# A change to a kernel

A Trainium2 kernel in raw Bass. Each change is traced through the code before it is run; then its result is given, and at the end why.

## The inputs

From the reference program:

~~~python
kernel_name = 'mk_dlrm_tower_d1_rec_r8_6693c5'
~~~

The reference program's inputs, by name, type and shape:

~~~text
r_dense_t: float32 [512, 256]
ids: int32 [512, 26]
tbl_0: float32 [12500, 64]
tbl_1: float32 [1000, 64]
tbl_2: float32 [12500, 64]
tbl_3: float32 [1000, 64]
tbl_4: float32 [1000, 64]
tbl_5: float32 [1000, 64]
tbl_6: float32 [12500, 64]
tbl_7: float32 [125000, 64]
tbl_8: float32 [1250, 64]
tbl_9: float32 [125000, 64]
tbl_10: float32 [125000, 64]
tbl_11: float32 [1250, 64]
tbl_12: float32 [12500, 64]
tbl_13: float32 [1250, 64]
tbl_14: float32 [12500, 64]
tbl_15: float32 [1000, 64]
tbl_16: float32 [1250, 64]
tbl_17: float32 [1250, 64]
tbl_18: float32 [1250, 64]
tbl_19: float32 [12500, 64]
tbl_20: float32 [1250, 64]
tbl_21: float32 [1250, 64]
tbl_22: float32 [1250, 64]
tbl_23: float32 [12500, 64]
tbl_24: float32 [12500, 64]
tbl_25: float32 [1250, 64]
W_top1: float32 [768, 512]
b_top1: float32 [512]
W_top2: float32 [512, 256]
b_top2: float32 [256]
W_top3: float32 [256, 1]
L0_rec_Wd: float32 [128, 256]
L0_rec_gd: float32 [128]
L0_rec_bd: float32 [128]
L0_rec_Ws: float32 [128, 64]
L0_rec_gs: float32 [128]
L0_rec_bs: float32 [128]
L0_rec_Wsi: float32 [32, 26]
L0_rec_gsi: float32 [32]
L0_rec_bsi: float32 [32]
L0_rec_Wl: float32 [512, 528]
L0_rec_gl: float32 [512]
L0_rec_bl: float32 [512]
~~~

## The kernel

This version passes the check below.

~~~python
from contextlib import ExitStack
import numpy as np
import concourse.bass as bass
from concourse import mybir
F32 = mybir.dt.float32
BF16 = mybir.dt.bfloat16
I32 = mybir.dt.int32
U32 = mybir.dt.uint32
ALU = mybir.AluOpType
ACT = mybir.ActivationFunctionType
AX = mybir.AxisListType
P = 128
BATCH, NT, D = 512, 26, 64
DENSE, E, PROJ = 256, 128, 32
MAXD, KEEP = 512, 384
F1, F2 = 512, 256
EPS = 1e-5
GROUPS = BATCH // P
HALF = P // 2
CHUNKS = HALF * NT // P
UNITS = 4
UB = HALF // UNITS
UNIT_CHUNKS = [range(0, 4), range(4, 7), range(7, 10), range(10, 13)]
COLS = PROJ + 2
SQ = PROJ // 8
SLOTS = PROJ // 4 + 1
LAST = SLOTS - 1
PAIR_SLOTS = [*range(SQ), LAST]
WS = len(PAIR_SLOTS)
SUMS = PROJ + COLS
NPAIR = (PROJ + 1) * PROJ // 2
PCH = 5
ZK, DK = KEEP // P, DENSE // P
MT1, MT2 = F1 // P, F2 // P
OT = MAXD // P
def a_pieces():
    out, off = [], 0
    for k in range(UNITS):
        unit = []
        for c in range(CHUNKS):
            lo = max(UB * k, (P * c) // NT)
            hi = min(UB * k + UB - 1, (P * c + P - 1) // NT)
            if lo <= hi:
                unit.append((c, lo, hi, off))
                off += hi - lo + 1
        out.append(unit)
    return out, off
PIECES, AB = a_pieces()
COL = {}
NCOL = 0
for _name, _n in (("wsT", E), ("ident", P), ("blk", P), ("eps", 1), ("gsr", E), ("gd", 1), ("bd", 1), ("gl", ZK),
                  ("bl", ZK), ("b1", MT1), ("b2", MT2), ("w3", MT2), ("grow", WS), ("gcol", WS), ("gI", PCH),
                  ("gJ", PCH), ("hI", PCH), ("hJ", PCH), ("one_row", 1), ("moved", SQ), ("own", AB),
                  ("wrow", CHUNKS * PROJ)):
    COL[_name] = (NCOL, NCOL + _n)
    NCOL += _n
PARTS = 3
BCOL = {}
NBCOL = 0
for _name, _n in (("bs", E), ("pick_bs", PARTS), ("pick_ws", PARTS), ("wsi", PROJ * NT)):
    BCOL[_name] = (NBCOL, NBCOL + _n)
    NBCOL += _n
def program(nc, t, out):
    ctx = ExitStack()
    with ctx:
        def sb(name, shape, dt=F32):
            return ctx.enter_context(nc.sbuf_tensor(name, shape, dt))
        def bank(name, shape):
            return ctx.enter_context(nc.psum_tensor(name, shape, F32))
        def sem(name):
            return ctx.enter_context(nc.semaphore(name))
        ids = sb("ids", [P, (GROUPS + 2) * 2 * CHUNKS], I32)
        cols = sb("cols", [P, NCOL])
        bcols = sb("bcols", [PARTS * PARTS, NBCOL])
        wdT = sb("wdT", [P, DK, E])
        denT = sb("denT", [P, DK, BATCH])
        w1d = sb("w1d", [P, DK, F1])
        w1z = sb("w1z", [P, ZK, F1])
        wf = sb("wf", [P, WS, MAXD])
        wlT = sb("wlT", [P, PCH, MAXD])
        ce = sb("ce", [P, 3, PCH, SUMS])
        w2 = sb("w2", [P, MT1, F2])
        loads = dict(ids=ids, cols=cols, late_cols=cols, bcols=bcols, wdT=wdT, denT=denT, w1d=w1d, w1z=w1z, wf=wf, wlT=wlT, ce=ce, w2=w2)
        early = COL["gsr"][0]
        first_loads = [("ids", [slice(None)]), ("cols", [slice(0, early)]), ("wdT", [slice(None)]), ("denT", [0, 1]),
                       ("late_cols", [slice(early, NCOL)]), ("w1d", [0, 1]), ("bcols", [slice(None)])]
        later_loads = [("ce", range(3)), ("wlT", range(PCH)), ("wf", range(WS)), ("w1z", range(ZK)),
                       ("w2", [slice(0, 2), slice(2, 4)])]
        count = {name: 16 * len(parts) for name, parts in first_loads + later_loads}
        def of(name):
            return cols[:, COL[name][0]:COL[name][1]]
        def col(name, i=0, p0=0, p1=P):
            return cols[p0:p1, COL[name][0] + i:COL[name][0] + i + 1]
        def bof(name):
            return bcols[:, BCOL[name][0]:BCOL[name][1]]
        ident = of("ident")
        base = ids[:, (GROUPS + 1) * 2 * CHUNKS:(GROUPS + 2) * 2 * CHUNKS]
        idx = sb("idx", [P, 2, 2 * CHUNKS], I32)
        mean = sb("mean", [P, 8])
        wsc = sb("wsc", [P, E])
        wse = sb("wse", [P, 2 * D])
        form = sb("form", [P, P])
        ypad = sb("ypad", [P, 2, E])
        nmean = sb("nmean", [P, CHUNKS])
        wcen = sb("wcen", [P, CHUNKS, PROJ])
        wbd = sb("wbd", [P, AB, PROJ])
        wdc = sb("wdc", [P, DK, E])
        jcol = sb("jcol", [P, PROJ])
        R9 = PARTS * PARTS
        whole = sb("whole", [R9, E + PROJ])
        split = sb("split", [R9, PARTS, E + PROJ], BF16)
        rest = sb("rest", [R9, 2, E + PROJ])
        bmean = sb("bmean", [R9, 2])
        bias_l = sb("bias_l", [P, E], BF16)
        picked = sb("picked", [R9, PROJ], BF16)
        bias_r = sb("bias_r", [P, UB, PROJ], BF16)
        xsq = sb("xsq", [P, GROUPS, E])
        xvar = sb("xvar", [P, GROUPS])
        xstd = sb("xstd", [P, GROUPS])
        xinv = sb("xinv", [P, GROUPS])
        xn = sb("xn", [P, GROUPS, E])
        xt = sb("xt", [P, BATCH])
        xone = sb("xone", [P, BATCH])
        dd = sb("dd", [P, MT1, BATCH])
        cm = sb("cm", [P, PCH, SUMS])
        cg = sb("cg", [P, 3, PCH])
        gg = sb("gg", [P, WS])
        fsum = sb("fsum", [P, WS])
        fmean = sb("fmean", [P, WS])
        emb = sb("emb", [P, CHUNKS, 2, D])
        embT = sb("embT", [P, 4, P])
        prod = sb("prod", [P, 4, P])
        var1 = sb("var1", [P, 8])
        std1 = sb("std1", [P, 8])
        inv1 = sb("inv1", [P, 8])
        embr = sb("embr", [P, CHUNKS, 2, D])
        aT = sb("aT", [P, UB * PROJ])
        sq = [sb(f"sq{h}", [P, UB * PROJ]) for h in range(2)]
        var2 = [sb(f"var2{h}", [P, UB]) for h in range(2)]
        std2 = [sb(f"std2{h}", [P, UB]) for h in range(2)]
        inv2 = [sb(f"inv2{h}", [P, UB]) for h in range(2)]
        u = [[sb(f"u{k}{h}", [P, UB, COLS]) for h in range(2)] for k in range(2)]
        zt = sb("zt", [P, SLOTS, P])
        zsq = sb("zsq", [P, MAXD])
        varz = sb("varz", [P, 1])
        stdz = sb("stdz", [P, 1])
        invz = sb("invz", [P, 1])
        zn = sb("zn", [P, KEEP])
        zT = sb("zT", [P, ZK, P])
        h1s = sb("h1s", [P, MT1, P])
        h1 = sb("h1", [P, MT1, P])
        h2 = sb("h2", [P, MT2, P])
        yrow = sb("yrow", [1, BATCH])
        first_root = sb("first_root", [P, 1])
        b_tr = bank("b_tr", [P, 4, P])
        b_t = bank("b_t", [P, 4, P])
        b_a = bank("b_a", [P, 512])
        b_y = [bank(f"b_y{h}", [P, UB * PROJ]) for h in range(2)]
        b_z = bank("b_z", [P, 2, 512])
        b_f = bank("b_f", [P, OT, P])
        dd_banks = [b_y[0][:], b_y[1][:], b_z[:, 0, :], b_z[:, 1, :]]
        bf = b_f[:].rearrange("p a b -> p (a b)")
        loaded = {n: sem(f"loaded_{n}") for n in count}
        gathered = [sem(f"gathered_{c}") for c in range(CHUNKS)]
        idx_ready = sem("idx_ready")
        chunk_free = sem("chunk_free")
        set_up = sem("set_up")
        wsc_ready = sem("wsc_ready")
        wsc_turned = sem("wsc_turned")
        wse_ready = sem("wse_ready")
        square_done = sem("square_done")
        form_ready = sem("form_ready")
        wdc_ready = sem("wdc_ready")
        dense_done = sem("dense_done")
        xvar_ready = sem("xvar_ready")
        xstd_ready = sem("xstd_ready")
        xn_ready = sem("xn_ready")
        x_turned = sem("x_turned")
        xt_ready = sem("xt_ready")
        tiles_cleared = sem("tiles_cleared")
        tiles_set = sem("tiles_set")
        xsum_done = sem("xsum_done")
        xone_ready = sem("xone_ready")
        wbd_ready = sem("wbd_ready")
        ypad_ready = sem("ypad_ready")
        u_ones = sem("u_ones")
        cm_ready = sem("cm_ready")
        bs_placed = sem("bs_placed")
        bias_ready = sem("bias_ready")
        sum_rows_done = sem("sum_rows_done")
        sum_rows_ready = sem("sum_rows_ready")
        wf_ready = sem("wf_ready")
        wf_scaled = sem("wf_scaled")
        fmean_ready = sem("fmean_ready")
        gg_ready = sem("gg_ready")
        dd_done = sem("dd_done")
        dd_ready = sem("dd_ready")
        emb_turned = sem("emb_turned")
        embT_ready = sem("embT_ready")
        form_done = sem("form_done")
        prod_ready = sem("prod_ready")
        sum1_ready = sem("sum1_ready")
        var1_ready = sem("var1_ready")
        std1_ready = sem("std1_ready")
        inv1_ready = sem("inv1_ready")
        embr_ready = sem("embr_ready")
        a_done = sem("a_done")
        aT_ready = sem("aT_ready")
        y_done = sem("y_done")
        sq_ready = sem("sq_ready")
        var2_ready = sem("var2_ready")
        std2_ready = sem("std2_ready")
        inv2_ready = sem("inv2_ready")
        u_ready = sem("u_ready")
        gram_done = sem("gram_done")
        zt_ready = sem("zt_ready")
        zt_x_ready = sem("zt_x_ready")
        pairs_done = sem("pairs_done")
        zt_seen = sem("zt_seen")
        zt_moved = sem("zt_moved")
        move_seen = sem("move_seen")
        zt_packed = sem("zt_packed")
        varz_ready = sem("varz_ready")
        stdz_ready = sem("stdz_ready")
        invz_ready = sem("invz_ready")
        zn_ready = sem("zn_ready")
        z_turned = sem("z_turned")
        zT_ready = sem("zT_ready")
        h1_summed = sem("h1_summed")
        h1_done = sem("h1_done")
        h1_ready = sem("h1_ready")
        h2_done = sem("h2_done")
        h2_ready = sem("h2_ready")
        out_done = sem("out_done")
        yrow_ready = sem("yrow_ready")
        stored = sem("stored")
        block = ctx.enter_context(nc.Block())
        def wait(eng, s, value):
            if not isinstance(value, int) or value > 0:
                eng.wait_ge(s, value)
        def upto(s, k):
            return UNITS * s + k + 1
        def walk(eng, slot, after_first=None):
            for k in range(UNITS):
                slot(0, k, True, False)
            if after_first:
                after_first()
            with eng.Fori(1, GROUPS) as s:
                for k in range(UNITS):
                    slot(s, k, True, True)
            for k in range(UNITS):
                slot(GROUPS, k, False, True)
        def earlier(s, k, back, cur, prev):
            return (s, k - back, cur) if k >= back else (s - 1, k - back + UNITS, prev)
        def gram_copy(k, h, r):
            q = 32 * (2 * (k % 2) + h)
            n = SLOTS if r < COLS - PROJ else SLOTS - 1
            b0 = HALF * h + UB * k
            src = b_z[q:q + PROJ, :, 0:8 * COLS].rearrange("p t (g c) -> p t g c", c=COLS)[:, :, :, r:r + 4 * (n - 1) + 1:4]
            dst = zt[32 * r:32 * r + PROJ, 0:n, b0:b0 + UB].rearrange("p s (t g) -> p t g s", t=2)
            return dst, src
        @block.sync
        def _(sp):
            for n, parts in first_loads:
                for part in parts:
                    src = t["cols" if n == "late_cols" else n]
                    sp.dma_start(loads[n][:, part], src[:, part]).then_inc(loaded[n], 16)
            later = [(n, part) for n, parts in later_loads for part in parts]
            for i, (n, part) in enumerate(later):
                if i % 2 == 0:
                    sp.wait_ge(gathered[i // 2], 32)
                sp.dma_start(loads[n][:, part], t[n][:, part]).then_inc(loaded[n], 16)
            sp.wait_ge(yrow_ready, GROUPS + 1)
            sp.dma_start(out.rearrange("b o -> o b"), yrow[0:1, :]).then_inc(stored, 16)
            sp.wait_ge(stored, 16)
        @block.gpsimd
        def _(pool):
            SPLIT = 7
            NI = 2 * CHUNKS
            for tile in (ypad[:], bias_l[:], bias_r[:], jcol[:], zt[:, LAST, :]):
                nc.gpsimd.memset(tile, 0.0).then_inc(tiles_cleared, 1)
            pool.wait_ge(tiles_cleared, 5)
            nc.gpsimd.memset(jcol[:, 0:1], 1.0).then_inc(tiles_set, 1)
            nc.gpsimd.memset(yrow[:], 0.0).then_inc(yrow_ready, 1)
            for k in range(2):
                for h in range(2):
                    nc.gpsimd.memset(u[k][h][:, :, PROJ + 1], 1.0).then_inc(tiles_set, 1)
            pool.wait_ge(loaded["ids"], count["ids"])
            def index(s, late, count):
                lo, hi = (0, 2 * SPLIT) if not late else (2 * SPLIT, NI)
                at = bass.ds(s * NI + lo, hi - lo) if not isinstance(s, int) else slice(s * NI + lo, s * NI + hi)
                nc.gpsimd.tensor_tensor(idx[:, late, lo:hi], ids[:, at], base[:, lo:hi], ALU.add).then_inc(idx_ready, 1)
                pool.wait_ge(idx_ready, count)
            def gather(s, chunks, late):
                for c in chunks:
                    k = next(k for k in range(UNITS) if c in UNIT_CHUNKS[k])
                    if not isinstance(s, int):
                        pool.wait_ge(embr_ready, upto(s - 1, k))
                        pool.sem_inc(chunk_free, 1)
                    for h in range(2):
                        nc.gpsimd.indirect_dma_start(
                            emb[:, c, h, :], None, t["table"],
                            bass.IndirectOffsetOnAxis(ap=idx[:, late, 2 * c + h:2 * c + h + 1].bitcast(U32), axis=0),
                        ).then_inc(gathered[c], 16)
            index(0, 0, 1)
            index(0, 1, 2)
            gather(0, range(SPLIT), 0)
            gather(0, range(SPLIT, CHUNKS), 1)
            for c in range(SPLIT):
                pool.wait_ge(gathered[c], 32)
            index(1, 0, 3)
            with pool.Fori(1, GROUPS) as s:
                gather(s, range(SPLIT), 0)
                for c in range(SPLIT, CHUNKS):
                    pool.wait_ge(gathered[c], 32 * s)
                index(s, 1, 2 * s + 2)
                gather(s, range(SPLIT, CHUNKS), 1)
                for c in range(SPLIT):
                    pool.wait_ge(gathered[c], 32 * s + 32)
                index(s + 1, 0, 2 * s + 3)
        @block.tensor
        def _(pe):
            pe.wait_ge(wsc_ready, 1)
            nc.tensor.transpose(b_tr[:, 0, :], wsc[:], ident).then_inc(wsc_turned, 1)
            pe.wait_ge(wse_ready, 1)
            nc.tensor.matmul(b_t[:, 0, :], wse[:], wse[:], start=True, stop=True).then_inc(square_done, 1)
            pe.wait_ge(form_ready, 1)
            def dense_product():
                pe.wait_ge(wdc_ready, 1)
                pe.wait_ge(loaded["denT"], count["denT"])
                for g in range(GROUPS):
                    for i in range(DK):
                        mm = nc.tensor.matmul(b_f[:, g, :], denT[:, i, P * g:P * g + P], wdc[:, i, :], start=(i == 0), stop=(i == DK - 1))
                mm.then_inc(dense_done, 1)
            def first_layer_dense(blocks):
                pe.wait_ge(loaded["w1d"], count["w1d"])
                for m in blocks:
                    for i in range(DK):
                        mm = nc.tensor.matmul(dd_banks[m], w1d[:, i, P * m:P * m + P], denT[:, i, :], start=(i == 0), stop=(i == DK - 1))
                    mm.then_inc(dd_done, 1)
            def turn_x():
                pe.wait_ge(xn_ready, 1)
                for g in range(GROUPS):
                    mm = nc.tensor.transpose(b_f[:, g, :], xn[:, g, :], ident)
                mm.then_inc(x_turned, 1)
            def sum_x():
                pe.wait_ge(tiles_set, 1)
                pe.wait_ge(xt_ready, 1)
                nc.tensor.matmul(b_a[64:96, :], jcol[:], xt[:], start=True, stop=True).then_inc(xsum_done, 1)
            def sum_rows():
                pe.wait_ge(cm_ready, 1)
                pe.wait_ge(loaded["wlT"], count["wlT"])
                for c in range(PCH):
                    mm = nc.tensor.matmul(bf[0:SUMS], cm[:, c, :], wlT[:, c, :], start=(c == 0), stop=(c == PCH - 1))
                mm.then_inc(sum_rows_done, 1)
            def gram(s, k, h, prev):
                U = upto(s, k)
                pe.wait_ge(u_ready, 4 * U - 2 + 2 * h)
                if not prev and k == 0 and h == 0:
                    pe.wait_ge(tiles_set, 5)
                    pe.wait_ge(dd_ready, MT1)
                wait(pe, zt_ready, 2 * U - 5 + h)
                q = 32 * (2 * (k % 2) + h)
                uu = u[k % 2][h]
                for g in range(UB):
                    mm = nc.tensor.matmul(b_z[q:q + PROJ, g // 8, COLS * (g % 8):COLS * (g % 8) + COLS],
                                          uu[:, g, 0:PROJ], uu[:, g, :], start=True, stop=True)
                mm.then_inc(gram_done, 1)
            def slot(s, k, cur, prev):
                ms, mk, m_on = earlier(s, k, 1, cur, prev)
                gs_, gk, g_on = earlier(s, k, 2, cur, prev)
                if cur:
                    for i, c in enumerate(UNIT_CHUNKS[k]):
                        pe.wait_ge(gathered[c], 32 * (s + 1))
                        mm = nc.tensor.transpose(b_tr[:, i, :], emb[:, c].rearrange("p h d -> p (h d)"), ident)
                    mm.then_inc(emb_turned, 1)
                if m_on:
                    if not prev and k == 1:
                        pe.wait_ge(wbd_ready, 1)
                        pe.wait_ge(xone_ready, 1)
                    pe.wait_ge(embr_ready, upto(ms, mk))
                    for i, (c, lo, hi, off) in enumerate(PIECES[mk]):
                        nb = hi - lo + 1
                        o = (lo - UB * mk) * PROJ
                        mm = nc.tensor.matmul(b_a[:, o:o + nb * PROJ], embr[:, c].rearrange("p h d -> p (h d)"),
                                              wbd[:, off:off + nb, :].rearrange("p b q -> p (b q)"),
                                              start=(i == 0), stop=(i == len(PIECES[mk]) - 1), skip_group_check=True)
                    mm.then_inc(a_done, 1)
                if prev and k == 3:
                    pe.wait_ge(zn_ready, s)
                    for i in range(ZK):
                        mm = nc.tensor.transpose(b_f[:, i, :], zn[:, P * i:P * i + P], ident)
                    mm.then_inc(z_turned, 1)
                if cur:
                    pe.wait_ge(embT_ready, upto(s, k))
                    wait(pe, prod_ready, upto(s, k) - 1)
                    for i, c in enumerate(UNIT_CHUNKS[k]):
                        mm = nc.tensor.matmul(b_t[:, i, :], embT[:, i, :], form[:], start=True, stop=True)
                    mm.then_inc(form_done, 1)
                if g_on:
                    gram(gs_, gk, 0, prev)
                if prev and k == 3:
                    pe.wait_ge(loaded["w1z"], count["w1z"])
                    pe.wait_ge(zT_ready, s)
                    for m in range(MT1):
                        for i in range(ZK):
                            mm = nc.tensor.matmul(b_f[:, m, :], w1z[:, i, P * m:P * m + P], zT[:, i, :], start=(i == 0), stop=(i == ZK - 1))
                    mm.then_inc(h1_done, 1)
                if m_on:
                    if not prev and k == 1:
                        pe.wait_ge(ypad_ready, 1)
                        pe.wait_ge(bias_ready, 1)
                        pe.wait_ge(tiles_set, 1)
                        pe.wait_ge(dd_ready, 2)
                    pe.wait_ge(aT_ready, upto(ms, mk))
                    wait(pe, u_ready, 4 * upto(ms, mk) - 4)
                    for h in range(2):
                        nc.tensor.matmul(b_y[h][:], ypad[:, h, :], aT[:], start=True, stop=False)
                        nc.tensor.matmul(b_y[h][:], bias_l[:], bias_r[:].rearrange("p a b -> p (a b)"), start=False, stop=True).then_inc(y_done, 1)
                if prev and k == 2:
                    pe.wait_ge(zt_packed, s)
                    pe.wait_ge(zt_x_ready, s)
                    pe.wait_ge(yrow_ready, s)
                    pe.wait_ge(wf_ready, WS)
                    for i, slot_ in enumerate(PAIR_SLOTS):
                        mm = nc.tensor.matmul(bf, zt[:, slot_, :], wf[:, i, :], start=(i == 0), stop=(i == WS - 1))
                    mm.then_inc(pairs_done, 1)
                if prev and k == 3:
                    pe.wait_ge(loaded["w2"], count["w2"])
                    pe.wait_ge(h1_ready, s)
                    for m in range(MT2):
                        for i in range(MT1):
                            mm = nc.tensor.matmul(b_a[:, P * m:P * m + P], w2[:, i, P * m:P * m + P], h1[:, i, :], start=(i == 0), stop=(i == MT1 - 1))
                    mm.then_inc(h2_done, 1)
                if g_on:
                    gram(gs_, gk, 1, prev)
                if prev and k == 3:
                    pe.wait_ge(h2_ready, s)
                    for i in range(MT2):
                        mm = nc.tensor.matmul(b_f[0:1, 0, :], col("w3", i), h2[:, i, :], start=(i == 0), stop=(i == MT2 - 1))
                    mm.then_inc(out_done, 1)
                if cur and not prev:
                    if k == 0:
                        sum_x()
                        first_layer_dense([2, 3])
                    if k == 2:
                        sum_rows()
            dense_product()
            first_layer_dense([0, 1])
            turn_x()
            walk(pe, slot)
        @block.scalar
        def _(act):
            act.wait_ge(loaded["cols"], count["cols"])
            nc.scalar.activation(first_root[:], col("eps"), ACT.Sqrt)
            act.wait_ge(wsc_turned, 1)
            nc.scalar.copy(wse[:], b_tr[:, 0, :]).then_inc(wse_ready, 1)
            def x_std():
                act.wait_ge(dense_done, 1)
                for g in range(GROUPS):
                    nc.scalar.activation(xsq[:, g, :], b_f[:, g, :], ACT.Square, accum_out=xvar[:, g:g + 1]).then_inc(xvar_ready, 1)
                act.wait_ge(xvar_ready, GROUPS)
                nc.scalar.activation(xstd[:], xvar[:], ACT.Sqrt, scale=1.0 / E, bias=col("eps")).then_inc(xstd_ready, 1)
            def first_layer_dense(blocks):
                act.wait_ge(loaded["late_cols"], count["late_cols"])
                for m in blocks:
                    act.wait_ge(dd_done, m + 1)
                    nc.scalar.activation(dd[:, m, :], dd_banks[m], ACT.Identity, bias=col("b1", m)).then_inc(dd_ready, 1)
            def x_columns():
                act.wait_ge(x_turned, 1)
                nc.scalar.activation(xt[:], bf, ACT.Identity, scale=col("gd"), bias=col("bd")).then_inc(xt_ready, 1)
            def pair_rows_scale(slots):
                act.wait_ge(loaded["wf"], count["wf"])
                act.wait_ge(gg_ready, 1)
                for i in slots:
                    nc.scalar.activation(wf[:, i, :], wf[:, i, :], ACT.Identity, scale=gg[:, i:i + 1],
                                         accum_out=fsum[:, i:i + 1]).then_inc(wf_scaled, 1)
            def pair_rows_centre(slots):
                act.wait_ge(fmean_ready, 1)
                for i in slots:
                    nc.scalar.activation(wf[:, i, :], wf[:, i, :], ACT.Identity, bias=fmean[:, i:i + 1]).then_inc(wf_ready, 1)
            def copy_gram(s, k, h):
                act.wait_ge(gram_done, 2 * upto(s, k) - 1 + h)
                if k == 0 and h == 0 and (not isinstance(s, int) or s > 0):
                    act.wait_ge(pairs_done, s)
                for r in range(4):
                    ins = nc.scalar.copy(*gram_copy(k, h, r))
                ins.then_inc(zt_ready, 1)
            def second_root(s, k, h):
                act.wait_ge(var2_ready, 2 * upto(s, k) - 1 + h)
                nc.scalar.activation(std2[h][:], var2[h][:], ACT.Sqrt, scale=1.0 / PROJ, bias=col("eps")).then_inc(std2_ready, 1)
            def slot(s, k, cur, prev):
                ms, mk, m_on = earlier(s, k, 1, cur, prev)
                gs_, gk, g_on = earlier(s, k, 2, cur, prev)
                hs, hk, h_on = earlier(s, k, 3, cur, prev)
                if cur:
                    n = len(UNIT_CHUNKS[k])
                    act.wait_ge(emb_turned, upto(s, k))
                    nc.scalar.copy(embT[:, 0:n, :], b_tr[:, 0:n, :]).then_inc(embT_ready, 1)
                if g_on and k != 3:
                    second_root(gs_, gk, 1)
                if m_on:
                    act.wait_ge(a_done, upto(ms, mk))
                    nc.scalar.copy(aT[:], b_a[:]).then_inc(aT_ready, 1)
                if prev and k == 3:
                    act.wait_ge(z_turned, s)
                    for i in range(ZK):
                        ins = nc.scalar.activation(zT[:, i, :], b_f[:, i, :], ACT.Identity, scale=col("gl", i), bias=col("bl", i))
                    ins.then_inc(zT_ready, 1)
                if h_on and hk == 0:
                    copy_gram(hs, hk, 0)
                    at = slice(P * hs, P * hs + P) if isinstance(hs, int) else bass.ds(P * hs, P)
                    if not prev:
                        act.wait_ge(tiles_set, 1)
                        act.wait_ge(xone_ready, 1)
                    nc.scalar.copy(zt[64:96, LAST, :], xone[64:96, at]).then_inc(zt_x_ready, 1)
                if h_on:
                    copy_gram(hs, hk, 1)
                if g_on and gk > 0:
                    copy_gram(gs_, gk, 0)
                if cur:
                    n = 2 * len(UNIT_CHUNKS[k])
                    act.wait_ge(var1_ready, upto(s, k))
                    nc.scalar.activation(std1[:, 0:n], var1[:, 0:n], ACT.Sqrt).then_inc(std1_ready, 1)
                if prev and k == 3:
                    act.wait_ge(h1_summed, s)
                    nc.scalar.activation(h1[:], h1s[:], ACT.Relu).then_inc(h1_ready, 1)
                if m_on:
                    for h in range(2):
                        act.wait_ge(y_done, 2 * upto(ms, mk) - 1 + h)
                        nc.scalar.activation(sq[h][:], b_y[h][:], ACT.Square).then_inc(sq_ready, 1)
                    second_root(ms, mk, 0)
                    if k == 2:
                        second_root(ms, mk, 1)
                if prev and k == 2:
                    act.wait_ge(pairs_done, s)
                    nc.scalar.activation(zsq[:], bf, ACT.Square, accum_out=varz[:]).then_inc(varz_ready, 1)
                    act.wait_ge(varz_ready, s)
                    nc.scalar.activation(stdz[:], varz[:], ACT.Sqrt, scale=1.0 / MAXD, bias=col("eps")).then_inc(stdz_ready, 1)
                if prev and k == 3:
                    act.wait_ge(h2_done, s)
                    for m in range(MT2):
                        ins = nc.scalar.activation(h2[:, m, :], b_a[:, P * m:P * m + P], ACT.Relu, bias=col("b2", m))
                    ins.then_inc(h2_ready, 1)
                if cur and not prev:
                    if k == 0:
                        first_layer_dense([2, 3])
                    if k == 2:
                        pair_rows_scale(range(SQ))
                    if k == 3:
                        pair_rows_centre(range(SQ))
            x_std()
            first_layer_dense([0, 1])
            x_columns()
            walk(act, slot)
        @block.vector
        def _(dve):
            step = [0]
            def done(ins):
                step[0] += 1
                ins.then_inc(set_up, 1)
                dve.wait_ge(set_up, step[0])
            def ready(ins, s):
                ins.then_inc(s, 1)
                dve.wait_ge(s, 1)
            v = nc.vector
            dve.wait_ge(loaded["cols"], count["cols"])
            done(v.tensor_reduce(mean[:, 0:1], of("wsT"), AX.X, ALU.add))
            done(v.tensor_scalar(mean[:, 1:2], mean[:, 0:1], -1.0 / E, None, ALU.mult))
            ready(v.tensor_scalar(wsc[:], of("wsT"), mean[:, 1:2], None, ALU.add), wsc_ready)
            dve.wait_ge(loaded["wdT"], count["wdT"])
            done(v.tensor_reduce(mean[:, 2:4], wdT[:], AX.X, ALU.add))
            done(v.tensor_scalar(mean[:, 4:6], mean[:, 2:4], -1.0 / E, None, ALU.mult))
            for i in range(DK):
                ins = v.tensor_scalar(wdc[:, i, :], wdT[:, i, :], mean[:, 4 + i:5 + i], None, ALU.add)
            ready(ins, wdc_ready)
            dve.wait_ge(square_done, 1)
            ready(v.scalar_tensor_tensor(out=form[:], in0=b_t[:, 0, :], scalar=1.0 / E, in1=of("blk"), op0=ALU.mult, op1=ALU.mult), form_ready)
            dve.wait_ge(loaded["late_cols"], count["late_cols"])
            wrow = of("wrow").rearrange("p (c q) -> p c q", q=PROJ)
            done(v.tensor_reduce(nmean[:], wrow, AX.X, ALU.add))
            done(v.tensor_scalar(nmean[:], nmean[:], -1.0 / PROJ, None, ALU.mult))
            done(v.tensor_tensor(wcen[:], wrow, nmean[:].unsqueeze(2).broadcast_to([P, CHUNKS, PROJ]), ALU.add))
            for unit in PIECES:
                for c, lo, hi, off in unit:
                    nb = hi - lo + 1
                    ins = v.tensor_tensor(wbd[:, off:off + nb, :], wcen[:, c:c + 1, :].broadcast_to([P, nb, PROJ]),
                                          cols[:, COL["own"][0] + off:COL["own"][0] + off + nb].unsqueeze(2).broadcast_to([P, nb, PROJ]), ALU.mult)
            ready(ins, wbd_ready)
            def projection_weights():
                dve.wait_ge(tiles_set, 1)
                gsr = COL["gsr"]
                for h in range(2):
                    p = slice(64 * h, 64 * h + 64)
                    ins = v.tensor_tensor(ypad[p, h, :], wsc[p, :], cols[p, gsr[0]:gsr[1]], ALU.mult)
                ready(ins, ypad_ready)
                dve.wait_ge(loaded["bcols"], count["bcols"])
                v.tensor_copy(whole[:, 0:E], bof("bs")).then_inc(bs_placed, 1)
                wsum = whole[:, E:E + PROJ]
                done(v.tensor_reduce(wsum, bof("wsi").rearrange("p (q n) -> p q n", n=NT), AX.X, ALU.add))
                done(v.tensor_reduce(bmean[:, 0:1], wsum, AX.X, ALU.add))
                done(v.tensor_scalar(bmean[:, 1:2], bmean[:, 0:1], -1.0 / PROJ, None, ALU.mult))
                done(v.tensor_scalar(wsum, wsum, bmean[:, 1:2], None, ALU.add))
                dve.wait_ge(bs_placed, 1)
                done(v.tensor_copy(split[:, 0, :], whole[:]))
                done(v.tensor_tensor(rest[:, 0, :], whole[:], split[:, 0, :], ALU.subtract))
                done(v.tensor_copy(split[:, 1, :], rest[:, 0, :]))
                done(v.tensor_tensor(rest[:, 1, :], rest[:, 0, :], split[:, 1, :], ALU.subtract))
                done(v.tensor_copy(split[:, 2, :], rest[:, 1, :]))
                both = ((slice(0, E), "pick_bs", bias_l[0:R9, :]), (slice(E, E + PROJ), "pick_ws", picked[:]))
                for w, pick, dst in both:
                    ins = v.tensor_scalar(dst, split[:, 0, w], bof(pick)[:, 0:1], None, ALU.mult)
                done(ins)
                for j in (1, 2):
                    for w, pick, dst in both:
                        ins = v.scalar_tensor_tensor(out=dst, in0=split[:, j, w], scalar=bof(pick)[:, j:j + 1], in1=dst,
                                                     op0=ALU.mult, op1=ALU.add)
                    done(ins)
                ready(v.tensor_copy(bias_r[0:R9], picked[:].unsqueeze(1).broadcast_to([R9, UB, PROJ])), bias_ready)
            def x_scale():
                dve.wait_ge(xstd_ready, 1)
                done(v.reciprocal(xinv[:], xstd[:]))
                v.tensor_tensor(xn[:], b_f[:], xinv[:].unsqueeze(2).broadcast_to([P, GROUPS, E]), ALU.mult).then_inc(xn_ready, 1)
            def x_rows():
                dve.wait_ge(xsum_done, 1)
                ready(v.tensor_scalar(xone[64:96, :], b_a[64:96, :], col("one_row", 0, 64, 96), None, ALU.add), xone_ready)
            def sum_coefficients():
                ready(v.tensor_tensor(gg[:], of("gcol"), of("grow"), ALU.mult), gg_ready)
                dve.wait_ge(loaded["ce"], count["ce"])
                v.tensor_tensor(cg[:, 0, :], of("gI"), of("hJ"), ALU.mult)
                v.tensor_tensor(cg[:, 1, :], of("gJ"), of("hI"), ALU.mult)
                done(v.tensor_tensor(cg[:, 2, :], of("hI"), of("hJ"), ALU.mult))
                for c in range(PCH):
                    ins = v.tensor_scalar(cm[:, c, :], ce[:, 0, c, :], cg[:, 0, c:c + 1], None, ALU.mult)
                done(ins)
                for j in (1, 2):
                    for c in range(PCH):
                        ins = v.scalar_tensor_tensor(out=cm[:, c, :], in0=ce[:, j, c, :], scalar=cg[:, j, c:c + 1], in1=cm[:, c, :],
                                                     op0=ALU.mult, op1=ALU.add)
                    if j == 1:
                        done(ins)
                ready(ins, cm_ready)
            def pair_means():
                dve.wait_ge(wf_scaled, SQ)
                v.tensor_scalar(fmean[:, 0:SQ], fsum[:, 0:SQ], -1.0 / MAXD, None, ALU.mult).then_inc(fmean_ready, 1)
            def last_pair_rows():
                r, L = slice(0, SUMS), slice(WS - 1, WS)
                dve.wait_ge(sum_rows_done, 1)
                done(v.scalar_tensor_tensor(out=wf[r, WS - 1, :], in0=wf[r, WS - 1, :], scalar=gg[r, L], in1=bf[r], op0=ALU.mult, op1=ALU.add))
                done(v.tensor_reduce(fsum[:, L], wf[:, WS - 1, :], AX.X, ALU.add))
                done(v.tensor_scalar(fmean[:, L], fsum[:, L], -1.0 / MAXD, None, ALU.mult))
                v.tensor_scalar(wf[:, WS - 1, :], wf[:, WS - 1, :], fmean[:, L], None, ALU.add).then_inc(wf_ready, 1)
            def slot(s, k, cur, prev):
                ms, mk, m_on = earlier(s, k, 1, cur, prev)
                gs_, gk, g_on = earlier(s, k, 2, cur, prev)
                if prev and k == 2:
                    dve.wait_ge(zt_ready, 2 * UNITS * s)
                    dve.sem_inc(zt_seen, 1)
                    v.stream_shuffle(zt[:, SQ:2 * SQ, :], zt[:, SQ:2 * SQ, :], [16 + i % 16 for i in range(32)]).then_inc(zt_moved, 1)
                    dve.wait_ge(zt_moved, s)
                    dve.sem_inc(move_seen, 1)
                    v.copy_predicated(zt[:, 0:SQ, :], of("moved").bitcast(U32).unsqueeze(2).broadcast_to([P, SQ, P]),
                                      zt[:, SQ:2 * SQ, :]).then_inc(zt_packed, 1)
                if cur and not prev and k == 3:
                    pair_means()
                if cur:
                    c0, n = UNIT_CHUNKS[k][0], len(UNIT_CHUNKS[k])
                    U = upto(s, k)
                    src = emb[:, c0:c0 + n]
                    dve.wait_ge(form_done, U)
                    v.tensor_tensor(prod[:, 0:n, :], b_t[:, 0:n, :], src.rearrange("p c h d -> p c (h d)"), ALU.mult).then_inc(prod_ready, 1)
                    dve.wait_ge(prod_ready, U)
                    v.tensor_reduce(var1[:, 0:2 * n], prod[:, 0:n, :].rearrange("p c (h d) -> p (c h) d", h=2), AX.X, ALU.add).then_inc(sum1_ready, 1)
                    dve.wait_ge(sum1_ready, U)
                    v.tensor_scalar(var1[:, 0:2 * n], var1[:, 0:2 * n], 0.0, EPS, ALU.max, ALU.add).then_inc(var1_ready, 1)
                    dve.wait_ge(std1_ready, U)
                    v.reciprocal(inv1[:, 0:2 * n], std1[:, 0:2 * n]).then_inc(inv1_ready, 1)
                    dve.wait_ge(inv1_ready, U)
                    v.tensor_tensor(embr[:, c0:c0 + n].rearrange("p c h d -> p (c h) d"), src.rearrange("p c h d -> p (c h) d"),
                                    inv1[:, 0:2 * n].unsqueeze(2).broadcast_to([P, 2 * n, D]), ALU.mult).then_inc(embr_ready, 1)
                if prev and k == 3:
                    dve.wait_ge(h1_done, s)
                    at = slice(P * (s - 1), P * s) if isinstance(s, int) else bass.ds(P * (s - 1), P)
                    v.tensor_tensor(h1s[:], b_f[:], dd[:, :, at], ALU.add).then_inc(h1_summed, 1)
                if m_on:
                    if not prev and k == 1:
                        dve.wait_ge(xt_ready, 1)
                    for h in range(2):
                        N = 2 * upto(ms, mk) - 1 + h
                        dve.wait_ge(sq_ready, N)
                        v.tensor_reduce(var2[h][:], sq[h][:].rearrange("p (b q) -> p b q", q=PROJ), AX.X, ALU.add).then_inc(var2_ready, 1)
                    for h in range(2):
                        N = 2 * upto(ms, mk) - 1 + h
                        uu = u[mk % 2][h]
                        dve.wait_ge(std2_ready, N)
                        v.reciprocal(inv2[h][:], std2[h][:]).then_inc(inv2_ready, 1)
                        b0 = P * ms + HALF * h + UB * mk
                        at = slice(b0, b0 + UB) if isinstance(ms, int) else bass.ds(b0, UB)
                        v.tensor_copy(uu[:, :, PROJ], xt[:, at]).then_inc(u_ready, 1)
                        dve.wait_ge(inv2_ready, N)
                        v.tensor_tensor(uu[:, :, 0:PROJ], b_y[h][:].rearrange("p (b q) -> p b q", q=PROJ),
                                        inv2[h][:].unsqueeze(2).broadcast_to([P, UB, PROJ]), ALU.mult).then_inc(u_ready, 1)
                if prev and k == 2:
                    dve.wait_ge(stdz_ready, s)
                    v.reciprocal(invz[:], stdz[:]).then_inc(invz_ready, 1)
                    dve.wait_ge(invz_ready, s)
                    v.tensor_scalar(zn[:], bf[:, 0:KEEP], invz[:], None, ALU.mult).then_inc(zn_ready, 1)
                if prev and k == 3:
                    dve.wait_ge(out_done, s)
                    at = slice(P * (s - 1), P * s) if isinstance(s, int) else bass.ds(P * (s - 1), P)
                    v.tensor_copy(yrow[0:1, at], b_f[0:1, 0, :]).then_inc(yrow_ready, 1)
                if cur and not prev:
                    if k == 0:
                        x_rows()
                    if k == 1:
                        sum_coefficients()
                    if k == 3:
                        last_pair_rows()
            x_scale()
            projection_weights()
            walk(dve, slot)
def shape_constants():
    rows = [12500, 1000, 12500, 1000, 1000, 1000, 12500, 125000, 1250, 125000, 125000, 1250, 12500, 1250, 12500, 1000,
            1250, 1250, 1250, 12500, 1250, 1250, 1250, 12500, 12500, 1250]
    first = np.concatenate([[0], np.cumsum(rows)[:-1]]).astype(np.int32)
    f = np.arange(CHUNKS * P)
    row_b, row_n = (f // NT).reshape(CHUNKS, P), (f % NT).reshape(CHUNKS, P)
    return first, row_b, row_n
def lay_out(inputs):
    g = {k: np.asarray(v) for k, v in inputs.items()}
    first, row_b, row_n = shape_constants()
    a = {}
    a["table"] = np.concatenate([g[f"tbl_{i}"] for i in range(NT)], axis=0)
    ids = g["ids"].reshape(GROUPS, 2, HALF, NT)
    joined = ids[:, :, row_b, row_n].transpose(3, 0, 2, 1).reshape(P, -1)
    base = np.repeat(first[row_n].T[:, :, None], 2, axis=2).reshape(P, -1)
    a["ids"] = np.ascontiguousarray(np.concatenate([joined, np.zeros_like(base), base], axis=1))
    wsi = g["L0_rec_Wsi"]
    a["wdT"] = np.ascontiguousarray(g["L0_rec_Wd"].T.reshape(DK, P, E).transpose(1, 0, 2))
    a["denT"] = np.ascontiguousarray(g["r_dense_t"].T.reshape(DK, P, BATCH).transpose(1, 0, 2))
    wl, gsi, bsi = g["L0_rec_Wl"], g["L0_rec_gsi"], g["L0_rec_bsi"]
    ti, tj = np.tril_indices(PROJ + 1, k=-1)
    pair = {(int(i), int(j)): n for n, (i, j) in enumerate(zip(ti, tj))}
    wf = np.zeros((4, PROJ, WS, MAXD), np.float32)
    grow, gcol = np.ones((2, 4, PROJ, WS), np.float32)
    moved = np.zeros((4, PROJ, SQ), np.float32)
    M = PROJ // 2
    for c in range(M):
        s, r = c // 4, c % 4
        for p in range(PROJ):
            i, j = (M + c, M + p) if p < c else (p, c)
            moved[r, p, s] = p < c
            grow[r, p, s], gcol[r, p, s] = gsi[i], gsi[j]
            if i > j:
                wf[r, p, s] = wl[:, pair[i + 1, j + 1]]
    for p in range(PROJ):
        wf[0, p, WS - 1] = wl[:, pair[p + 1, 0]]
        grow[0, p, WS - 1] = gsi[p]
    a["wf"] = wf.reshape(P, WS, MAXD)
    wlT = np.zeros((PCH * P, MAXD), np.float32)
    wlT[:NPAIR] = wl.T
    a["wlT"] = np.ascontiguousarray(wlT.reshape(PCH, P, MAXD).transpose(1, 0, 2))
    ce = np.zeros((3, PCH * P, P), np.float32)
    n = np.arange(NPAIR)
    real = tj > 0
    ce[0, n[real], 32 + ti[real] - 1] = 1.0
    ce[1, n[real], 32 + tj[real] - 1] = 1.0
    ce[1, n[~real], 64] = 1.0
    ce[2, n[real], 65] = E
    a["ce"] = np.ascontiguousarray(ce.reshape(3, PCH, P, P).transpose(2, 0, 1, 3)[:, :, :, :SUMS])
    w1 = np.concatenate([g["W_top1"][:KEEP], g["W_top1"][MAXD:]], axis=0)
    w1 = w1.reshape(ZK + DK, P, F1).transpose(1, 0, 2)
    a["w1z"], a["w1d"] = np.ascontiguousarray(w1[:, :ZK]), np.ascontiguousarray(w1[:, ZK:])
    a["w2"] = np.ascontiguousarray(g["W_top2"].reshape(MT1, P, F2).transpose(1, 0, 2))
    cols = np.zeros((P, NCOL), np.float32)
    def put(name, values):
        cols[:, COL[name][0]:COL[name][1]] = values
    put("wsT", np.concatenate([g["L0_rec_Ws"].T] * 2, axis=0))
    put("ident", np.eye(P))
    put("blk", np.kron(np.eye(2), np.ones((D, D))))
    put("gsr", g["L0_rec_gs"])
    put("wrow", wsi.T[row_n].transpose(1, 0, 2).reshape(P, -1))
    own = np.zeros((P, AB), np.float32)
    for unit in PIECES:
        for c, lo, hi, off in unit:
            own[:, off:off + hi - lo + 1] = row_b[c][:, None] == np.arange(lo, hi + 1)
    put("own", own)
    put("gd", g["L0_rec_gd"].reshape(P, 1))
    put("bd", g["L0_rec_bd"].reshape(P, 1))
    put("gl", g["L0_rec_gl"][:KEEP].reshape(ZK, P).T)
    put("bl", g["L0_rec_bl"][:KEEP].reshape(ZK, P).T)
    put("b1", g["b_top1"].reshape(MT1, P).T)
    put("b2", g["b_top2"].reshape(MT2, P).T)
    put("w3", g["W_top3"].reshape(MT2, P).T)
    put("grow", grow.reshape(P, WS))
    put("gcol", gcol.reshape(P, WS))
    put("moved", moved.reshape(P, SQ))
    def pairs(values, x_value):
        full = np.zeros(PCH * P, np.float32)
        full[:NPAIR] = values
        full[:NPAIR][x_value[0]] = x_value[1]
        return full.reshape(PCH, P).T
    never = np.zeros(NPAIR, bool)
    put("gI", pairs(gsi[ti - 1], (never, 0.0)))
    put("hI", pairs(bsi[ti - 1], (never, 0.0)))
    put("gJ", pairs(gsi[np.maximum(tj, 1) - 1], (~real, 1.0)))
    put("hJ", pairs(bsi[np.maximum(tj, 1) - 1], (~real, 0.0)))
    put("eps", EPS)
    cols[65, COL["one_row"][0]] = 1.0
    a["cols"] = cols
    bcols = np.zeros((PARTS * PARTS, NBCOL), np.float32)
    bcols[:, BCOL["bs"][0]:BCOL["bs"][1]] = g["L0_rec_bs"]
    bcols[:, BCOL["wsi"][0]:BCOL["wsi"][1]] = wsi.reshape(-1)
    for i in range(PARTS):
        for j in range(PARTS):
            bcols[PARTS * i + j, BCOL["pick_bs"][0] + i] = 1.0
            bcols[PARTS * i + j, BCOL["pick_ws"][0] + j] = 1.0
    a["bcols"] = bcols
    return a
def kernel(**inputs):
    import concourse.bacc as _bacc
    from concourse.bass_utils import run_bass_kernel_spmd as _run
    arrays = lay_out(inputs)
    nc = _bacc.Bacc("TRN2", target_bir_lowering=False, num_devices=1)
    t = {n: nc.dram_tensor("in_" + n, v.shape, mybir.dt.from_np(v.dtype), kind="ExternalInput").ap() for n, v in arrays.items()}
    out = nc.dram_tensor("out", (BATCH, 1), F32, kind="ExternalOutput").ap()
    program(nc, t, out)
    r = _run(nc, [{"in_" + n: v for n, v in arrays.items()}], core_ids=[0])
    return r.results[0]["out"]
~~~

## The check

Each version is built for the chip and then run in the instruction-level simulator with its race detector on. The run must end, and the outputs must be finite and agree with the reference within bounds. A version can fail by a data race, a semaphore race, a deadlock, NaN or inf, wrong values, a read of memory that it has not written, or a refusal by the build. The simulator fills memory that was never written with NaN and refuses most reads of bytes that still belong to an earlier tile.

## Change 1, to the kernel above

~~~diff
--- before.py
+++ after.py
@@ -353,6 +353,9 @@
                 for c in range(PCH):
                     mm = nc.tensor.matmul(bf[0:SUMS], cm[:, c, :], wlT[:, c, :], start=(c == 0), stop=(c == PCH - 1))
                 mm.then_inc(sum_rows_done, 1)
+            def keep_warm(n):
+                for i in range(n):
+                    nc.tensor.matmul(b_tr[:].rearrange("p a b -> p (a b)"), bias_l[:], bias_r[:].rearrange("p a b -> p (a b)"), start=True, stop=True)
             def gram(s, k, h, prev):
                 U = upto(s, k)
                 pe.wait_ge(u_ready, 4 * U - 2 + 2 * h)
@@ -391,6 +394,8 @@
                     for i in range(ZK):
                         mm = nc.tensor.transpose(b_f[:, i, :], zn[:, P * i:P * i + P], ident)
                     mm.then_inc(z_turned, 1)
+                    if not cur:
+                        keep_warm(5)
                 if cur:
                     pe.wait_ge(embT_ready, upto(s, k))
                     wait(pe, prod_ready, upto(s, k) - 1)
@@ -401,11 +406,14 @@
                     gram(gs_, gk, 0, prev)
                 if prev and k == 3:
                     pe.wait_ge(loaded["w1z"], count["w1z"])
-                    pe.wait_ge(zT_ready, s)
+                    pe.wait_ge(zT_ready, ZK * s)
                     for m in range(MT1):
                         for i in range(ZK):
                             mm = nc.tensor.matmul(b_f[:, m, :], w1z[:, i, P * m:P * m + P], zT[:, i, :], start=(i == 0), stop=(i == ZK - 1))
-                    mm.then_inc(h1_done, 1)
+                        if m % 2 == 1:
+                            mm.then_inc(h1_done, 1)
+                    if not cur:
+                        keep_warm(5)
                 if m_on:
                     if not prev and k == 1:
                         pe.wait_ge(ypad_ready, 1)
@@ -425,15 +433,19 @@
                     for i, slot_ in enumerate(PAIR_SLOTS):
                         mm = nc.tensor.matmul(bf, zt[:, slot_, :], wf[:, i, :], start=(i == 0), stop=(i == WS - 1))
                     mm.then_inc(pairs_done, 1)
+                    if not cur:
+                        keep_warm(8)
                 if prev and k == 3:
                     pe.wait_ge(loaded["w2"], count["w2"])
-                    pe.wait_ge(h1_ready, s)
+                    pe.wait_ge(h1_ready, 2 * s)
                     for m in range(MT2):
                         for i in range(MT1):
                             mm = nc.tensor.matmul(b_a[:, P * m:P * m + P], w2[:, i, P * m:P * m + P], h1[:, i, :], start=(i == 0), stop=(i == MT1 - 1))
                     mm.then_inc(h2_done, 1)
                 if g_on:
                     gram(gs_, gk, 1, prev)
+                if not cur and k < 2:
+                    keep_warm((8, 12)[k])
                 if prev and k == 3:
                     pe.wait_ge(h2_ready, s)
                     for i in range(MT2):
@@ -505,8 +517,7 @@
                 if prev and k == 3:
                     act.wait_ge(z_turned, s)
                     for i in range(ZK):
-                        ins = nc.scalar.activation(zT[:, i, :], b_f[:, i, :], ACT.Identity, scale=col("gl", i), bias=col("bl", i))
-                    ins.then_inc(zT_ready, 1)
+                        nc.scalar.activation(zT[:, i, :], b_f[:, i, :], ACT.Identity, scale=col("gl", i), bias=col("bl", i)).then_inc(zT_ready, 1)
                 if h_on and hk == 0:
                     copy_gram(hs, hk, 0)
                     at = slice(P * hs, P * hs + P) if isinstance(hs, int) else bass.ds(P * hs, P)
@@ -523,8 +534,9 @@
                     act.wait_ge(var1_ready, upto(s, k))
                     nc.scalar.activation(std1[:, 0:n], var1[:, 0:n], ACT.Sqrt).then_inc(std1_ready, 1)
                 if prev and k == 3:
-                    act.wait_ge(h1_summed, s)
-                    nc.scalar.activation(h1[:], h1s[:], ACT.Relu).then_inc(h1_ready, 1)
+                    for m in (0, 2):
+                        act.wait_ge(h1_summed, 2 * s - 1 + m // 2)
+                        nc.scalar.activation(h1[:, m:m + 2, :], h1s[:, m:m + 2, :], ACT.Relu).then_inc(h1_ready, 1)
                 if m_on:
                     for h in range(2):
                         act.wait_ge(y_done, 2 * upto(ms, mk) - 1 + h)
@@ -679,9 +691,10 @@
                     v.tensor_tensor(embr[:, c0:c0 + n].rearrange("p c h d -> p (c h) d"), src.rearrange("p c h d -> p (c h) d"),
                                     inv1[:, 0:2 * n].unsqueeze(2).broadcast_to([P, 2 * n, D]), ALU.mult).then_inc(embr_ready, 1)
                 if prev and k == 3:
-                    dve.wait_ge(h1_done, s)
                     at = slice(P * (s - 1), P * s) if isinstance(s, int) else bass.ds(P * (s - 1), P)
-                    v.tensor_tensor(h1s[:], b_f[:], dd[:, :, at], ALU.add).then_inc(h1_summed, 1)
+                    for m in (0, 2):
+                        dve.wait_ge(h1_done, 2 * s - 1 + m // 2)
+                        v.tensor_tensor(h1s[:, m:m + 2, :], b_f[:, m:m + 2, :], dd[:, m:m + 2, at], ALU.add).then_inc(h1_summed, 1)
                 if m_on:
                     if not prev and k == 1:
                         dve.wait_ge(xt_ready, 1)
~~~

### Trace

1. The diff, in order.
 - New `keep_warm(n)`: n matmuls of `bias_l` by `bias_r` into the whole of `b_tr`, with no semaphore.
 - Tail-only calls (`not cur`): 5 after `z_turned`, 5 after the h1 product, 8 after `pairs_done`, and 8 or 12 in slots 0 and 1.
 - PE waits `zT_ready` at `ZK * s`; ACT increments it once per piece.
 - PE increments `h1_done` after m = 1 and m = 3.
 - PE waits `h1_ready` at `2 * s`.
 - ACT makes `h1` in two halves, waiting on `h1_summed` at 2s-1 and 2s.
 - DVE adds `b_f` and `dd` in two halves, waiting on `h1_done` at 2s-1 and 2s.

2. `keep_warm` operands. `bias_l` is [128, 128] bf16 and `bias_r` is [128, 16, 32] bf16, so the output is 128 partitions by 512 fp32 columns. `b_tr` is [P, 4, 128] fp32, or 2048 bytes, exactly one bank. Both operands share a dtype, and the same pair already feeds `b_y[h]`. Shapes and placement are legal.

3. Who writes those operands first? Pool memsets both tiles (`tiles_cleared`, whose effect reaches DVE through `tiles_set`). DVE then writes rows 0 to 8 and ends with `ready(..., bias_ready)`. PE waits `bias_ready` in slot (0, 1) and again reaches nothing earlier, since `keep_warm` runs only at s = GROUPS. The later matmuls use settled bytes.

4. Can `keep_warm` overwrite a `b_tr` that is still being read? The last transposes into `b_tr` are slot (3, 3), and ACT copies them with `nc.scalar.copy(embT[:, 0:n, :], b_tr[:, 0:n, :]).then_inc(embT_ready, 1)`. PE waits `embT_ready` at upto(3, 3) = 16 in that same slot, before its form matmuls. The first `keep_warm` comes one slot later. No reader of `b_tr` remains, and the successive writers are all PE. Closed by the wait at 16.

5. `zT_ready` counts. ACT adds 3 per group: 3, 6, 9, 12 for s = 1 to 4. PE waits at 3, 6, 9, 12. All three reads of `b_f` by ACT complete before PE rewrites that bank with the h1 product. The transposes into `b_f` were likewise one signal after all three. Closed, with bank `b_f` held by one engine at a time.

6. `h1_done`, `h1_summed`, `h1_ready` counts. For s = 1, PE raises `h1_done` to 1 after m = 1 and 2 after m = 3. DVE waits at 1 (m = 0: 2 - 1 + 0) and 2 (m = 2: 2 - 1 + 1). ACT waits on `h1_summed` at 1 and 2, and PE on `h1_ready` at 2. For s = 2 the values are 3, 4; for s = 4 they are 7, 8. Each semaphore has one incrementing engine whose instructions are in order. No deadlock: PE does not wait for DVE between m = 1 and m = 2, and the h2 product follows both halves.

7. Reuse of `h1s`, `h1`, `dd`. DVE writes `h1s[:, 0:2]` for s = 2 only after `h1_done` = 3, which PE reaches after the group-1 wait `h1_ready` >= 2, so ACT has read `h1s`. ACT writes `h1` for s = 2 after `h2_done` of group 1, since it waits that for h2 in slot 3 of group 1. `dd[:, m:m + 2, at]` is [128, 2, 128], matching both other operands. Closed.

8. Is bank `b_f` still held by one engine at a time in the h1 product? `b_f` is [P, 4, 128] fp32: 4 x 128 x 4 = 2048 bytes, one bank. Block m occupies bytes 512m to 512m + 511, on all 128 partitions. PE issues for m = 0, 1 six matmuls, with the increment on the sixth, then at once m = 2, 3, six more, into bytes 1024 to 2047. Nothing on PE stands between the increment and these matmuls.

9. On the other side, DVE at `h1_done` = 2s-1 runs `v.tensor_tensor(h1s[:, m:m + 2, :], b_f[:, m:m + 2, :], ...)` with m = 0, reading bytes 0 to 1023 of the same bank in all four quadrants. Before the change, `dve.wait_ge(h1_done, s)` covered all twelve matmuls; that wait is what ordered the read after the last write. Now nothing orders the first half's read against the writes of m = 2 and m = 3.

10. Do the disjoint columns save it? The Trainium skill's page "PSUM — Partial Sum Buffer" says that a TensorE write and a VectorE access to one bank and quadrant at once raise a collision even at disjoint columns, and that guarding must go by bank and quadrant rather than address. Both accesses span partitions 0 to 127, so no quadrant separates them. The written values themselves are right: `start=True` at m = 2 clears bits, not data, so m = 0, 1 remain readable in value.

11. Could DVE be late on every schedule, so that the two never overlap? In slot (s, 3) DVE may still be on the embr work when s < GROUPS, which can hide it. At s = 4 `cur` is false, so DVE skips that work and stands at `wait_ge(h1_done, 7)` after `zn`; the increment releases it while six fp32 matmuls follow. The overlap there is expected, and in any case no semaphore excludes it.

12. Other bank neighbours. `keep_warm` touches only `b_tr`, while ACT and DVE in the tail read `b_f`, `b_a`, `b_y` and `b_z`, all other tensors. `b_f[0:1, 0, :]` for the output follows `h2_ready`, after every h1 read. No second fault appears.

13. Weighing. Counts, shapes and warm-up operands hold. The fault is the half-bank hand-over of `b_f`: PE writes blocks 2 and 3 while DVE reads blocks 0 and 1, unordered. The forecast is a PSUM bank conflict reported as a race; the remaining doubt is whether the detector judges by bank or only by bytes.

Verdict before the run: it fails with a data race (chance of passing: 21 in 100).

### Result

The version failed with a data race.

~~~text
PsumBankConflict: PSUM bank conflict (core 0): DVE READ(b_f) and the earlier PE WRITE(b_f) both use PSUM bank 7, partitions 0-31, and nothing orders them: the earlier instruction is PE instruction #328 and engine DVE is only synchronized with PE instructions through #322.
Prior Instruction I-869 :  PE Matmult out=[dt.float32@b_f_set+384:[[512, 128], [1, 128]]] in=[dt.float32@zT_set+256:[[384, 128], [1, 128]], dt.float32@w1z_set+1408:[[1536, 128], [1, 128]]] start_tensor_calc=False stop_tensor_calc=True tile_size=(128, 128) tile_position=(0, 0)  update:S[h1_done]++1
Current Instruction I-1777 : DVE TensorTensor out=[dt.float32@h1s_set:[[512, 128], [1, 256]]] in=[dt.float32@b_f_set:[[512, 128], [1, 256]], dt.float32@dd_set:R[DVE_tmp_1780][[2048, 128], [512, 2], [1, 128]]] op=AluOpType.add  update:S[h1_summed]++1
~~~

## Trying a fix

Steps 8 and 9 found this: I-869 is PE #328, the m = 3 write at b_f_set+384; I-1777 is the m = 0 DVE read, synchronized only through #322, the m = 1 increment. The halves need separate banks; b_tr is free once embT_ready is met, with keep_warm moved to b_t.

~~~diff
--- before.py
+++ after.py
@@ -356,5 +356,5 @@
             def keep_warm(n):
                 for i in range(n):
-                    nc.tensor.matmul(b_tr[:].rearrange("p a b -> p (a b)"), bias_l[:], bias_r[:].rearrange("p a b -> p (a b)"), start=True, stop=True)
+                    nc.tensor.matmul(b_t[:].rearrange("p a b -> p (a b)"), bias_l[:], bias_r[:].rearrange("p a b -> p (a b)"), start=True, stop=True)
             def gram(s, k, h, prev):
                 U = upto(s, k)
@@ -410,5 +410,5 @@
                     for m in range(MT1):
                         for i in range(ZK):
-                            mm = nc.tensor.matmul(b_f[:, m, :], w1z[:, i, P * m:P * m + P], zT[:, i, :], start=(i == 0), stop=(i == ZK - 1))
+                            mm = nc.tensor.matmul((b_f, b_tr)[m // 2][:, m, :], w1z[:, i, P * m:P * m + P], zT[:, i, :], start=(i == 0), stop=(i == ZK - 1))
                         if m % 2 == 1:
                             mm.then_inc(h1_done, 1)
@@ -695,5 +695,5 @@
                     for m in (0, 2):
                         dve.wait_ge(h1_done, 2 * s - 1 + m // 2)
-                        v.tensor_tensor(h1s[:, m:m + 2, :], b_f[:, m:m + 2, :], dd[:, m:m + 2, at], ALU.add).then_inc(h1_summed, 1)
+                        v.tensor_tensor(h1s[:, m:m + 2, :], (b_f, b_tr)[m // 2][:, m:m + 2, :], dd[:, m:m + 2, at], ALU.add).then_inc(h1_summed, 1)
                 if m_on:
                     if not prev and k == 1:
~~~

PE now writes blocks 2 and 3 into b_tr while DVE reads blocks 0 and 1 from b_f. The next transposes into b_tr follow h1_ready at 2 * s, hence both DVE reads. keep_warm now writes b_t, whose last DVE read precedes embr_ready 16, awaited in slot (4, 0). No count or allocation changes. The remaining risk is a later fault that the bank conflict hid; a pass is likely. Chance of passing: 91 in 100.

The patched version passed the check.

The pass confirms that with `b_f` and `b_tr` holding one half each, no conflict or value error remains in the simulator; the patched version was not run on a chip. The patch cures the fault and keeps the half-by-half hand-over and every `keep_warm` call. `dve.wait_ge(h1_done, 2 * s)` before both reads would also close it, but would give up the first read's overlap with blocks 2 and 3.

## Why change 1 failed

The rule is that PSUM accesses by two engines must be ordered by bank and quadrant, not by address. It comes from the Trainium skill's page "PSUM — Partial Sum Buffer", and the checker applies the same rule. In the passing kernel, one `h1_done` after all twelve matmuls protected the read.

A run on a chip would be harmed whenever the two overlap: the page reports an error and mostly wrong reads, even at disjoint columns. That overlap was not run on a chip.

The trace in hindsight. The forecast of failure was right. Steps 8 to 10 hold and decided it: one bank, six matmuls after the increment, and collision by bank and quadrant despite disjoint columns.

Step 11 dwelt on the tail at s = 4, but the reported DVE instruction carries a register offset and so belongs to the loop copy. The step's "no semaphore excludes it" covers that case.

The result settles the doubt left in step 13: the detector judges by bank, since the write from element 384 and the read of elements 0 to 255 do not overlap.

The pass of the patched version agrees with step 12, which found no second fault.

To carry over. When a completion signal is split so that a reader starts on half of a PSUM tile, check whether the producer's remaining writes land in the same bank and quadrant; disjoint columns do not separate them.
